# A change to a kernel

A Trainium2 kernel in raw Bass. Each change is traced through the code before it is run; then its result is given, and at the end why.

## The inputs

From the reference program:

~~~python
kernel_name = 'mk_adaln_ffn_d1_seqx_r2_74cfd7'
~~~

The reference program's inputs, by name, type and shape:

~~~text
x: float32 [16, 512, 512]
itok_B_0_6: int32 [16]
L0_cond_down_w: float32 [8, 512, 128]
L0_cond_down_b: float32 [8, 128]
L0_cond_up_w: float32 [8, 128, 512]
L0_cond_up_b: float32 [8, 512]
L0_cond_ln_g: float32 [8, 512]
L0_cond_ln_b: float32 [8, 512]
L0_ffn_w_gate: float32 [1536, 512]
L0_ffn_w_up: float32 [1536, 512]
L0_ffn_w_down: float32 [512, 1536]
~~~

## The kernel

This version passes the check below. Parts that the changes do not touch are left out, as marked.

~~~python
import concourse.bass as bass
from concourse import mybir
from contextlib import ExitStack
F32, F16, BF16 = mybir.dt.float32, mybir.dt.float16, mybir.dt.bfloat16
I16, U16, I32, U32 = mybir.dt.int16, mybir.dt.uint16, mybir.dt.int32, mybir.dt.uint32
ALU = mybir.AluOpType
ACT = mybir.ActivationFunctionType
AX = mybir.AxisListType
P = 128
B, S, H = 16, 512, 512
KB = 128
I = 1536
HK = H // P
ST = S // P
TILE = HK * S
NB = 4
CH = NB * S
# ... lines 18 to 20 left out
NSL = 4
NG = 3
GP = I // NG
BLK = 32
NS = I * H // BLK // P
LN_EPS = 1e-5
QA = 32767.0
QW = 7.0
TINY = 1e-12
SIGQ = 65536.0
TOPS = (256.0, 4096.0, 1024.0)
NEG_BOUND = 0.28
PARTS = 3
NSG = B // 2 * NG
HS = SL // 2
NUH = 2 * NSL
NU = 12
# ... lines 38 to 44 stand in the diff
    r_scr = nc.dram_tensor("r_scr", (2, P, NS), F32).ap()
    gate_scr = nc.dram_tensor("gate_scr", (NCH, P, CH), F32).ap()
    up_scr = nc.dram_tensor("up_scr", (NCH, P, CH), F32).ap()
    b_scr = nc.dram_tensor("b_scr", (upb.shape[0], PARTS, H), BF16).ap()
    g_scr = nc.dram_tensor("g_scr", (NCH, P, CH), I16).ap()
    wdn_scr = nc.dram_tensor("wdn_scr", (NU, P, 2 * MC), F16).ap()
    with ExitStack() as ctx:
        def sb(name, shape, dt):
            return ctx.enter_context(nc.sbuf_tensor(name, shape, dt))
        def sem(name):
            return ctx.enter_context(nc.semaphore(name))
        def pair(name):
            return [sem(name + "0"), sem(name + "1")]
        A0 = 4096 + B * TILE * 4
        AEND = A0 + 46080
        hmem = sb("hmem", [P, AEND // 4], F32)
        arena = hmem[:, A0 // 4:AEND // 4]
# ... lines 62 to 80 left out
        def carve(mem, at, cols_, dt):
            size = 2 if dt in (F16, I16, U16, BF16) else 4
            v = mem[:, at // 4:(at + cols_ * size) // 4]
            return v if dt == F32 else v.bitcast(dt)
        hq = hmem[:, 0:16384].bitcast(I16)
        def mem3(mem, at, a, b):
            return carve(mem, at, a * b, F32).rearrange("p (a b) -> p a b", a=a)
# ... lines 88 to 90 left out
        hT = [mem3(hmem, slot(b), HK, S) for b in range(B)]
        bias_rest = hmem[0:n_prof, slot(8) // 4:slot(8) // 4 + H]
        bias_part = hmem[0:n_prof, slot(8) // 4 + H:slot(8) // 4 + H + PARTS * H // 2].bitcast(BF16).rearrange(
            "p (a h) -> p a h", a=PARTS)
        wu_hi, wu_lo = [carve(hmem, 65536 + n * 24576, NSL * SL, F16).rearrange("p (a b) -> p a b", b=SL)
# ... lines 96 to 98 left out
        prep = [[carve(hmem, prep_at[p] + n * 3072, HS, F32) for n in range(3)] + [carve(hmem, prep_i[p], HS, I16)]
                for p in R2]
        mats = [carve(hmem, prep_at[p], MC, F32) for p in R2]
        unit_r, unit_s = [[carve(hmem, prep_at[p] + 3584 + n * 2048, UC, F32) for p in R2] for n in R2]
        unit_q = [carve(hmem, prep_i[p], UC, I16) for p in R2]
        unit_lo, unit_hi = [[carve(hmem, prep_at[p] + 3584 + n * 2048, MC, F16) for p in R2] for n in R2]
        def blocks_of(v):
            return v.rearrange("p (a c) -> p a c", c=P)
        def mat(p, n):
            return mats[p][:, n * P:(n + 1) * P]
        nat = [[carve(hmem, at + p * 8192, 2048, F32) for p in R3] for at in (slot(11), 65536)]
        part_16 = [carve(hmem, slot(15 - p), NB * H, F16) for p in R2]
        part_q = [w.bitcast(I16) for w in part_16]
# ... lines 112 to 116 left out
        def small(mem, at, m):
            return [carve(mem, at + k * m * NS * 4, m * NS, F32) for k in range(5)]
        nat_m, nat_s, nat_t, nat_r, nat_c = zip(small(hmem, slot(10), 1)[:3] + [carve(arena, 43008 + n * NS * 4, NS, F32) for n in R2], small(hmem, 90112, 2))
        xin = [mem3(arena, p * 8192, ST, H) for p in R4]
        wdn = [mem3(arena, 32768 + p * 2048, HK, KB) for p in R2]
        wdn.append(wgs[:, 0, 2048:3072].bitcast(F32).rearrange("p (a b) -> p a b", a=HK))
# ... lines 123 to 128 left out
        zsb = [carve(hmem, p * 2048, S, F32) for p in R2]
# ... lines 130 to 134 left out
        M0 = A0 + 1024
        m_place = {1: 0, 6: 1, 2: 2, 5: 3, 7: 4, 3: 5, 4: 6}
        def m_slot(n, cols_, dt):
            return carve(hmem, M0 + n * 4096, cols_, dt)
        m_hi = {k_: m_slot(n, 2 * S, F16) for k_, n in m_place.items()}
        m_lo = {k_: carve(hmem, M0 + n * 4096 + 2048, 2 * S, F16) for k_, n in m_place.items()}
        RAW0, RAW1 = M0 + 28672, M0 - 16384
        assert RAW0 + 16384 == AEND
        g_raw = [hmem[:, at // 4:at // 4 + 2 * CH].rearrange("p (g b n) -> p g b n", g=2, b=2) for at in (RAW0, RAW1)]
        t_first = [m_slot(m_place[3], 2 * S, F32), carve(hmem, 16384, 2 * S, F32)]
        t_next = [carve(hmem, 111616 + p * 4096, 2 * S, F32) for p in R2]
        a_hi = [m_slot(0, TILE, F16), m_slot(4, TILE, F16)]
        a_lo = [m_slot(1, TILE, F16), m_slot(5, TILE, F16)]
        raw = [carve(hmem, RAW0 + 8192, CH, F32), carve(hmem, RAW1, CH, F32)]
        gin = [m_slot(2, CH, F32), carve(hmem, RAW0, CH, F32)]
        su16 = carve(hmem, 114688, CH, U16)
        wgf = wgs[:, :, :].rearrange("p a b -> p (a b)").bitcast(F32)
        wg1, wg2 = wgf[:, 0:3072], wgf[:, 3072:6144]
        gg = [m_slot(6, CH, I16), carve(wg1, 8192, CH, I16)]
        up_abs = carve(wg1, 0, CH, F32)
        sig = carve(wg2, 0, CH, F32)
        gq = carve(wg2, 8192, CH, I16)
        gin2 = [carve(wgf, 24576 + p * 4096, CH, I16) for p in range(2)]
        pin2 = [carve(hmem, RAW1 + 8192, CH, F32), m_slot(0, CH, F32)]
        uq = [carve(wgf, 32768 + p * 4096, CH, I16) for p in range(2)]
        g_top, u_top = [carve(hmem, 49152 + p * 4096, CH, I16) for p in range(2)]
# ... lines 161 to 166 stand in the diff
        def o_both(n):
            return o_mem[n % 9].rearrange("p (v m) -> p v m", v=2)
        def t_both(p, c):
            return carve(hmem, 65536 + p * 24576 + c * 4096, CH, F16).rearrange("p (v m) -> p v m", v=2)
        xr = [mem3(hmem, M0 + 16384 + n * 4096, 2, S) for n in range(XR)]
        carry = [mem3(wgf, 16384, 2, S), mem3(hmem, 114688, 2, S)]
        wd_at = [77824 + 3584 * n for n in range(3)] + [102400 + 3584 * n for n in range(3)] + [3584 * n for n in range(6)]
        wd_third = [carve(hmem, wd_at[n], m * 2 * MC, F16).rearrange("p (u c) -> p u c", u=m) for n, m in ((0, 3), (3, 3), (6, 6))]
        wd_mat = {1: 4, 2: 2, 3: 6, 4: 0, 5: 1, 6: 3, 7: 5}
        def wd(e, g, k_, part):
            return carve(hmem, wd_at[2 * e + g] + part * 2 * MC + wd_mat[k_] * 2 * P, P, F16)
        psum = ctx.enter_context(nc.psum_tensor("psum", [P, 8, 512], F32))
        half = [psum[:, 4 * p:4 * p + 4, :] for p in range(2)]
        half1 = [h.rearrange("p a n -> p (a n)") for h in half]
        halves = [slice(q * CH // 2, (q + 1) * CH // 2) for q in range(2)]
        pz, py, ptr = 0, [1, 2, 3], 4
# ... lines 183 to 185 left out
        names = ("smax0 smax1 smax2 sall0 sall1 sall2 F0 F1 F2 Fi0 Fi1 Fi2 hm hma sh rh "
                 "gm gp gma gpa shg sg rg cq qf fsig fu fpos fm fma fsel sf rf cG sgn um uma shu su ru cu "
                 "om oma sfu so ro cO cD gap nb near mg mh").split()
        def k(n, w=1):
            a = names.index(n)
            return K[:, a:a + w]
        ids_in = sem("ids_in")
        const_ok = sem("const_ok")
        kstep = sem("kstep")
        nat_in, nat_red = [sem("nat_in%d" % p) for p in range(3)], sem("nat_red")
        bias_in, bias_step, bias_ok, bias_out = sem("bias_in"), sem("bias_step"), sem("bias_ok"), sem("bias_out")
        smax_ok, sall_ok = sem("smax_ok"), sem("sall_ok")
        scales_ok, scr_out = sem("scales_ok"), sem("scr_out")
        prep_in, prep_q, filler_ok = pair("prep_in"), sem("prep_q"), sem("filler_ok")
        part_f16, part_tr, part_hi_ok, part_evac = sem("part_f16"), sem("part_tr"), sem("part_hi_ok"), sem("part_evac")
        prep_w, prep_hi, prep_lo = sem("prep_w"), sem("prep_hi"), sem("prep_lo")
        in_t, in_z, in_c = [[sem("in_%s%d" % (v, p)) for p in range(4)] for v in "tzc"]
        in_x, in_y = [sem("in_x%d" % p) for p in R4], [sem("in_y%d" % p) for p in R2]
        z_done, z_act, y_done, y_added = sem("z_done"), sem("z_act"), sem("y_done"), sem("y_added")
        bn_done, ag_done, var_ok, rstd_ok = sem("bn_done"), sem("ag_done"), sem("var_ok"), sem("rstd_ok")
        shift_ok, yn_ok, yn_half_ok, tr_done, h_evac = sem("shift_ok"), sem("yn_ok"), sem("yn_half_ok"), sem("tr_done"), sem("h_evac")
        hmax_ok = sem("hmax_ok")
        hm_ok, hma_ok = sem("hm_ok"), sem("hma_ok")
        hq_ok, hqa_ok = sem("hq_ok"), sem("hqa_ok")
        t_ok, mh_ok, m_ok, m_own = sem("t_ok"), sem("mh_ok"), sem("m_ok"), sem("m_own")
        p_done = {n: sem("p_done%d" % n) for n in range(1, 8)}
        c1_ok, u2_ok, u4_ok = sem("c1_ok"), sem("u2_ok"), sem("u4_ok")
        c11_ok, c12_ok, c21_ok, c22_ok = sem("c11_ok"), sem("c12_ok"), sem("c21_ok"), sem("c22_ok")
        g_abs, g_stored, wdn_out, wdn_in = sem("g_abs"), pair("g_stored"), sem("wdn_out"), sem("wdn_in")
        gm_ok, gma_ok, fsig_ok, flag_ok = sem("gm_ok"), sem("gma_ok"), sem("fsig_ok"), sem("flag_ok")
        f_in, f_q, f_sig, f_u, f_f = pair("f_in"), sem("f_q"), sem("f_sig"), sem("f_u"), sem("f_f")
        f_red, f_max, f_all = sem("f_red"), sem("f_max"), sem("f_all")
        hi2_ok, split2_ok = sem("hi2_ok"), sem("split2_ok")
        u_mm, u_half_mm, u_evac, u_red, u_stored = sem("u_mm"), sem("u_half_mm"), pair("u_evac"), pair("u_red"), pair("u_stored")
        gin_in, gq_ok, sig_ok, su_ok = pair("gin_in"), sem("gq_ok"), sem("sig_ok"), sem("su_ok")
        gg_ok, gg_stored = sem("gg_ok"), pair("gg_stored")
        um_ok, uma_ok, top_ok, cu_ok, flag2_ok = sem("um_ok"), sem("uma_ok"), sem("top_ok"), sem("cu_ok"), sem("flag2_ok")
# ... lines 223 to 229 stand in the diff
        quant_at = {4 + 2 * p: p for p in range(NG)}
        values_at = {5 + 2 * p: p for p in range(NG)}
        lower_at = {6 + 2 * p: p for p in range(NG)}
# ... lines 233 to 239 stand in the diff
        m_order = (1, 6, 2, 5, 7, 3, 4)
        m_first = (1, 2, 6, 5, 7, 3, 4)
        def m_count(i, k_):
            return 7 * i + (m_order if i else m_first).index(k_) + 1
        def mh_count(i, k_):
            return 7 * i - 2 + m_order.index(k_) + 1 if i else m_first.index(k_) - 1
        def t_count(i, n):
            return 4 * i + n
        def used(i, c):
            return 2 * NSG + 4 * i + (1, 2, 4)[c]
        def ready(i, g):
            return 2 * NSG + 4 * i + 3 + g
        kinds = ("c11", "c22", "c12", "c21")
        pads = ("c11", "c21", "c22", "c12")
# ... lines 254 to 258 left out
        def quadrant(i, kh, u):
            at = (2 * i + u) * TILE + kh * TILE // 2
            return hq[:, at:at + TILE // 2]
        def wait(engine, semaphore, value):
            if not (isinstance(value, int) and value <= 0):
                engine.wait_ge(semaphore, value)
# ... lines 265 to 271 left out
        def _(sp):
# ... lines 273 to 302 left out
                sp.dma_start(bup[b % 2], b_scr[bass.ds(p, 1)].rearrange("a r n -> (a r) n")).then_inc(in_y[b % 2], 16)
            def load_x_in(b):
                sp.dma_start(xin[b % 4], x[b].rearrange("(t p) h -> p t h", p=P)).then_inc(in_x[b % 4], 16)
            def load_item(t):
                p = t % 2
                if t >= 2:
                    sp.wait_ge(prep_lo, NG + t - 1)
                if t >= NUH + 2:
                    spill_unit(t - 2 - NUH)
                    sp.wait_ge(wdn_out, 32 * (t - 1 - NUH))
                if t < NUH:
                    s, cs, (w, r, s_) = t // 2, slice(t % 2 * HS, (t % 2 + 1) * HS), prep[p][:3]
# ... lines 315 to 323 stand in the diff
                                     rows[s, q, cs].partition_broadcast(BLK)).then_inc(prep_in[p], 16)
            def spill_unit(d):
                for n, src in enumerate((unit_hi[d % 2], unit_lo[d % 2])):
                    sp.dma_start(wdn_scr[d][:, n * MC:(n + 1) * MC], src).then_inc(wdn_out, 16)
            load_xT(0)
            sp.wait_ge(ids_in, 16)
            load_wd(0)
            load_col(0)
            load_xT(1)
            load_wd(1)
            load_col(1)
            sp.wait_ge(bias_ok, 1)
# ... lines 336 to 345 left out
            for b in range(B):
# ... lines 347 to 359 left out
                if b + 3 < B:
                    wait(sp, tr_done, 4 * b)
                    load_x_in(b + 3)
                    wait(sp, h_evac, 4 * b)
# ... lines 364 to 370 left out
            def store_gate(n, u):
                i, part = n // NG, n % NG
                for done in ((c11_ok, c21_ok), (c12_ok, c22_ok))[u]:
                    sp.wait_ge(done, 2 * n + 2)
                sp.dma_start(gate_scr[(2 * i + u) * CPB + part].rearrange("p (g n) -> p g n", g=2),
                             g_raw[n % 2][:, :, u, :]).then_inc(g_stored[n % 2], 16)
            for n in range(NSG - 1):
                if n > 0:
                    store_gate(n - 1, 1)
                if n == 4:
                    sp.wait_ge(hqa_ok, len(quant_act))
                    load_blocks(1, 1)
                if n in (6, 7):
                    load_blocks(1, 2, ((0,), (1, 2))[n - 6])
                if n == 11:
# ... lines 386 to 397 stand in the diff
                sp.wait_ge(p_done[q], 2 * NSG)
            for p in range(2):
                sp.wait_ge(g_stored[p], 32)
            def load_gate(n, p, done):
                sp.dma_start(gin[p], gate_scr[bass.ds(n, 1)].rearrange("a p n -> p (a n)")).then_inc(done[p], 16)
            load_gate(0, 0, gin_in)
            sp.wait_ge(g_stored[0], 16 * NCH // 2)
            sp.wait_ge(g_abs, 4 * (NSG - 1))
            load_gate(1, 1, gin_in)
            store_gate(NSG - 1, 1)
            store_gate(NSG - 1, 0)
            sp.wait_ge(g_stored[1], 16 * NCH // 2)
            for d in (NU - 2, NU - 1):
                sp.wait_ge(prep_lo, NG + NUH + d + 1)
# ... lines 412 to 423 left out
                sp.wait_ge(f_q, NCH)
                load_gate(0, 0, f_in)
                load_gate(1, 1, f_in)
            def up_chunk(n, m, uses, last):
                store_raw(n, m, u_evac, up_scr, u_stored, uses)
                sp.wait_ge(gg_ok, n + 1)
                if not last:
                    load_gate(n + 2, m % 2, gin_in)
                sp.dma_start(g_scr[bass.ds(n, 1)].rearrange("a p n -> p (a n)"), gg[m % 2]).then_inc(gg_stored[m % 2], 16)
            sp.wait_ge(wdn_out, 32 * NU)
            for n in range(2):
                sp.dma_start(wd_third[n], wdn_scr[3 * n:3 * n + 3].rearrange("u p c -> p u c")).then_inc(wdn_in, 16)
# ... lines 436 to 450 stand in the diff
                sp.wait_ge(u_evac[1], NCH // 2 + q)
                sp.dma_start(up_scr[NCH - 1][:, halves[q]], raw[1][:, halves[q]]).then_inc(u_stored[1], 16)
            for p in range(2):
                sp.wait_ge(u_stored[p], 16 * (NCH // 2 + p))
                sp.wait_ge(gg_stored[p], 16 * NCH // 2)
            def load_top(n):
                sp.dma_start(p_top, up_scr[bass.ds(n, 1)].rearrange("a p n -> p (a n)")).then_inc(d_in, 16)
                sp.dma_start(g_top, g_scr[bass.ds(n, 1)].rearrange("a p n -> p (a n)")).then_inc(d_in, 16)
            sp.wait_ge(top_ok, 1)
            at = sp.value_load(top_at[0:1, 0:1], min_val=0, max_val=NCH - 1)
# ... lines 461 to 467 stand in the diff
                with sp.Fori(0, NCH) as i:
                    sp.wait_ge(d_prod, i + 2)
                    load_top(i)
            def load_x(i, kind):
                q = 4 * i + kinds.index(kind)
# ... lines 473 to 480 stand in the diff
                    load_x(0, "c21")
                if n == 4:
                    load_x(0, "c22")
                    load_x(0, "c12")
                if i > 0 and r == 2:
                    load_x(i, "c11")
                    load_x(i, "c22")
                if i > 0 and r == 3:
                    load_x(i, "c12")
                if i > 0 and r == 5:
                    load_x(i, "c21")
            for n in range(XR):
                sp.wait_ge(x_moved[n], 32 * len(range(n, NQ, XR)) + 16 * (n == (NQ - 1) % XR))
        @block.gpsimd
        def _(pool):
            RMAX = bass.bass_isa.ReduceOp.max
            nc.gpsimd.memset(ident[:, :], 0.0).then_inc(const_ok, 1)
            nc.gpsimd.memset(ones[:, :], 1.0).then_inc(const_ok, 1)
            pool.wait_ge(const_ok, 2)
            nc.gpsimd.affine_select(out=ident[:, :], in_=ident[:, :], compare_op=ALU.not_equal, fill=1.0,
                                    base=0, pattern=[[-1, P]], channel_multiplier=1).then_inc(const_ok, 1)
            pool.wait_ge(const_ok, 3)
            for n in range(5):
                nc.gpsimd.tensor_copy(signs[:, n, :], ident[:, :]).then_inc(const_ok, 1)
            nc.gpsimd.memset(signs[:, 5, :], 0.0).then_inc(const_ok, 1)
            def all_max(after, count, src, dst, done):
                pool.wait_ge(after, count)
                nc.gpsimd.partition_all_reduce(dst, src, P, RMAX).then_inc(done, 1)
# ... lines 509 to 522 left out
            def w_lower(t):
                if t >= NUH:
                    p, d = t % 2, t - NUH
                    pool.wait_ge(prep_w, NG + t + 1)
                    nc.gpsimd.tensor_tensor(mat(p, 1), mat(p, 6), mat(p, 0), ALU.add).then_inc(prep_s, 1)
                    nc.gpsimd.tensor_tensor(mat(p, 5), mat(p, 4), mat(p, 6), ALU.subtract).then_inc(prep_s, 1)
                    pool.wait_ge(prep_s, 4 * d + 1)
                    nc.gpsimd.tensor_tensor(mat(p, 3), mat(p, 1), mat(p, 4), ALU.subtract).then_inc(prep_s, 1)
                    pool.wait_ge(prep_s, 4 * d + 3)
                    nc.gpsimd.tensor_tensor(mat(p, 6), mat(p, 2), mat(p, 3), ALU.subtract).then_inc(prep_s, 1)
                    src, hi, lo = mats[p], unit_hi[p], unit_lo[p]
# ... lines 534 to 537 left out
            def rstd(b):
                pool.wait_ge(var_ok, b + 1)
                wait(pool, yn_ok, b - 1)
# ... lines 541 to 553 left out
            for t in range(NUH + NU):
# ... lines 555 to 562 left out
            def pad(i, kind):
                q = 4 * i + kinds.index(kind)
                pool.wait_ge(x_moved[q % XR], 32 * (q // XR) + 16)
                pool.wait_ge(d_copy, 6 * i + {"c11": 2, "c21": 4, "c22": 6, "c12": 6}[kind])
                nc.gpsimd.tensor_tensor(xr[q % XR], xr[q % XR], carry[kind == "c21"], ALU.add).then_inc(d_add, 1)
            for i in range(B // 2):
                pad(i, "c11")
                pad(i, "c21")
# ... lines 571 to 573 left out
        def _(act):
# ... lines 575 to 588 left out
            def w_upper_u(t):
                if t < NUH:
                    act.wait_ge(prep_w, NG + t + 1)
                    nc.scalar.activation(half_slice(wu_hi, t), prep[t % 2][0], ACT.Copy).then_inc(prep_hi, 1)
                else:
                    act.wait_ge(prep_s, 4 * (t - NUH) + 4)
                    nc.scalar.activation(unit_hi[t % 2], mats[t % 2], ACT.Copy).then_inc(prep_hi, 1)
            def relu(b):
                act.wait_ge(in_c[b % 4], 16 * (b // 4) + 16)
                act.wait_ge(z_done, b + 1)
                wait(act, y_done, 4 * b - 4)
# ... lines 600 to 629 left out
            def evac(n, m, uses, mm, red, stored, done):
                act.wait_ge(mm, n + 1)
                wait(act, red[m % 2], uses)
                wait(act, stored[m % 2], 16 * uses)
                nc.scalar.activation(raw[m % 2], half1[m % 2], ACT.Copy).then_inc(done[m % 2], 1)
            def upper_h(j, s):
                nc.scalar.activation(a_hi[s], hq[:, bass.ds(j * TILE, TILE)], ACT.Copy).then_inc(hi2_ok, 1)
            def quant_h(j):
# ... lines 638 to 643 left out
                wait(act, hqa_ok, quant_act.index(j))
# ... lines 645 to 664 left out
            def upper_m(i, k_):
                wait(act, p_done[k_], 6 * i)
                if k_ in (1, 2, 3):
                    if i == 0:
                        act.wait_ge(m_ok, m_count(0, 7))
                    src = quadrant(i, *{1: (0, 0), 2: (1, 0), 3: (1, 1)}[k_])
                    wait_hq(act, 2 * i + (k_ == 3))
                    nc.scalar.activation(m_hi[k_], src, ACT.Copy).then_inc(mh_ok, 1)
                else:
                    n = {5: 1, 6: 2, 7: 3, 4: 4}[k_]
                    act.wait_ge(t_ok, t_count(i, n))
                    src = (t_next if i else t_first)[(n - 1) % 2]
                    nc.scalar.activation(m_hi[k_], src, ACT.Copy, scale=0.25).then_inc(mh_ok, 1)
            for n in range(NSG):
                i, part = n // NG, n % NG
# ... lines 680 to 685 stand in the diff
                    quant_h(3)
                elif part == 0:
                    upper_m(i, 7)
                    upper_m(i, 3)
                elif part == 2 and n < NSG - 1:
                    upper_m(i + 1, 1)
                elif part == 2:
                    act.wait_ge(p_done[1], 2 * NSG)
                    upper_h(0, 0)
                u2_copy(n)
                if n == 0:
                    upper_m(0, 7)
                if part == 2 and n < NSG - 1:
                    upper_m(i + 1, 6)
                if n == 1:
                    quant_h(13)
                    quant_h(5)
                u4_copy(n)
                if n == 0:
                    upper_m(0, 3)
                if part == 0:
                    upper_m(i, 4)
                if part == 2 and n < NSG - 1:
                    upper_m(i + 1, 2)
                    upper_m(i + 1, 5)
# ... lines 711 to 717 stand in the diff
            act.wait_ge(gma_ok, 2)
            nc.scalar.activation(k("fsig"), k("qf"), ACT.Sigmoid).then_inc(fsig_ok, 1)
            act.wait_ge(flag_ok, 1)
            flag = act.value_load(flag_sb[0:1, 0:1], min_val=0, max_val=1)
            def gate_sigmoid(n, p, uses, arrived, qdone, u_free, g_free, sdone):
                act.wait_ge(arrived[p], 16 * uses + 16)
                wait(act, g_free, n)
                nc.scalar.activation(gq, gin[p], ACT.Identity, scale=k("cq")).then_inc(qdone, 1)
                act.wait_ge(qdone, n + 1)
                wait(act, u_free, n)
                nc.scalar.activation(sig, gq, ACT.Sigmoid, scale=k("sg")).then_inc(sdone, 1)
            with act.If(flag > 0):
                for p in range(2):
# ... lines 731 to 739 left out
            def up_chunk(n, m, uses):
# ... lines 741 to 743 left out
                wait(act, u_red[(m + 1) % 2], uses + m % 2)
# ... lines 745 to 753 left out
            for m in range(5):
                up_chunk(42 + m, m, 21 + m // 2)
            gate_sigmoid(NCH - 1, 1, NCH // 2 - 1, gin_in, gq_ok, su_ok, gg_ok, sig_ok)
            act.wait_ge(u_red[1], NCH // 2 - 1)
            act.wait_ge(u_stored[1], 16 * (NCH // 2 - 1))
            act.wait_ge(u_red[0], NCH // 2)
            for q, (products, count) in enumerate(((u_half_mm, NCH), (u_mm, NCH))):
                act.wait_ge(products, count)
                nc.scalar.activation(raw[1][:, halves[q]], half1[1][:, halves[q]], ACT.Copy).then_inc(u_evac[1], 1)
                act.wait_ge(u_evac[1], NCH // 2 + q)
                nc.scalar.activation(up_abs[:, halves[q]], raw[1][:, halves[q]], ACT.Abs).then_inc(up_abs_ok, 1)
            def quant_top(n):
# ... lines 766 to 772 stand in the diff
            act.wait_ge(gg_stored[0], 16 * NCH // 2)
            quant_up(0)
            for q in range(2):
                act.wait_ge(top_in[q], 32)
                nc.scalar.activation(u_top[:, halves[q]], p_top[:, halves[q]], ACT.Abs, scale=k("cu")).then_inc(d_uq, 1)
            quant_up(1)
            act.wait_ge(flag2_ok, 1)
            flag2 = act.value_load(flag2_sb[0:1, 0:1], min_val=0, max_val=1)
            with act.If(flag2 > 0):
                with act.Fori(0, NCH) as i:
                    quant_top(i)
            def store_out(i, kind):
                q = 4 * i + kinds.index(kind)
                act.wait_ge(d_out, q + 1)
                act.dma_start(quadrant_of(out, i, kind), xr[q % XR]).then_inc(x_moved[q % XR], 16)
            def upper_o(n):
# ... lines 789 to 796 left out
                act.wait_ge(e_oq, n + 1)
                hi = o_both(n)[:, 0, :]
                nc.scalar.activation(hi, uq[n % 3], ACT.Identity, scale=1.0 / 64.0, bias=k("mg")).then_inc(e_up, 1)
                act.wait_ge(e_up, n - 2)
                nc.scalar.activation(hi, hi, ACT.Identity, scale=16.0, bias=k("mh")).then_inc(e_hi, 1)
            def carry_out(i, n):
                k_ = (1, 6, 5)[n]
                if n == 0:
                    wait(act, d_add, 4 * i)
                if n == 1:
                    wait(act, d_add, 4 * i - 2)
# ... lines 808 to 821 left out
            for i in range(B // 2):
                n0, more = 6 * i + 6, i + 1 < B // 2
                if i > 0:
# ... lines 825 to 828 left out
                    store_out(i - 1, "c21")
# ... lines 830 to 861 left out
            for g in R2:
                act.wait_ge(d_out, NQ + g)
                act.dma_start(quadrant_of(out, B // 2 - 1, "c21")[:, g, :], xr[(NQ - 1) % XR][:, g, :]).then_inc(
                    x_moved[(NQ - 1) % XR], 16)
        @block.vector
        def _(dve):
# ... lines 868 to 894 left out
                for m in range(m0, m0 + ms):
                    link(V.tensor_scalar(k("F%d" % m), k("F%d" % m), TOPS[m], None, ALU.mult))
                    link(V.tensor_scalar(k("Fi%d" % m), k("Fi%d" % m), 1.0 / TOPS[m], None, ALU.mult))
                for m in range(ms):
                    last = V.tensor_scalar(sn[:, m * NS:(m + 1) * NS], sc[:, m * NS:(m + 1) * NS],
                                           k("F%d" % (m0 + m)), None, ALU.mult)
                last.then_inc(scales_ok, 1)
            def part_quant(p):
                scale = nat_r[0][:, p * 64:(p + 1) * 64].rearrange("p (i b) -> p i b", i=NB).unsqueeze(3)
                wait(dve, prep_w, p - 1)
                V.tensor_tensor(part_q[p % 2].rearrange("p (i b e) -> p i b e", i=NB, e=BLK),
                                nat[0][p].rearrange("p (i b e) -> p i b e", i=NB, e=BLK),
# ... lines 907 to 913 stand in the diff
                    pw = mats[p].rearrange("p (a c) -> p a c", c=P)[:, 0:7:2, :]
                    pr, ps_, pq = [blocks_of(v[p]) for v in (unit_r, unit_s, unit_q)]
                V.tensor_tensor(pq, pw, pr, ALU.mult).then_inc(prep_q, 1)
                dve.wait_ge(prep_q, NG + t + 1)
                V.tensor_tensor(pw, pq, ps_, ALU.mult).then_inc(prep_w, 1)
            def lower_round(p, kt):
                dve.wait_ge(part_hi_ok, 2 * p + kt + 1)
                hi, lo = [wgs[:, 2 * p + kt, n * 1792:(n + 1) * 1792].rearrange("p (q c) -> p q c", q=2) for n in range(2)]
                V.scalar_tensor_tensor(lo[:, :, 0:512], part_ps[0], 4.0, hi[:, :, 0:512], ALU.mult, ALU.subtract)
                V.scalar_tensor_tensor(lo[:, :, 512:896], part_ps[1], 1.0, hi[:, :, 512:896],
                                       ALU.mult, ALU.subtract).then_inc(part_evac, 1)
            V.memset(k("mg"), 1536.0)
            V.memset(k("mh"), -24576.0)
            V.memset(carve(hmem, 0, S, BF16), 0.0).then_inc(filler_ok, 1)
# ... lines 928 to 1008 left out
            def quant_h(j):
                wait(dve, hq_ok, quant_dve.index(j))
                V.tensor_scalar(hq[:, j * TILE:(j + 1) * TILE], hT[j].rearrange("p k n -> p (k n)"),
                                k("rh"), None, ALU.mult).then_inc(hq_ok, 1)
            def sums(n, product, copied, bank, at, copy_at, done, kind):
                for g in range(2):
# ... lines 1015 to 1018 left out
                    V.tensor_tensor_reduce(view[:, at * S:(at + 1) * S], bank[:, g, :], view[:, copy_at * S:(copy_at + 1) * S],
                                           1.0, 0.0, ALU.add, ALU.max, gpos[:, col_:col_ + 1]).then_inc(done, 1)
            def c11(n):
                sums(n, 2, c1_ok, z_bank, 0, 0, c11_ok, 0)
            def c21(n):
# ... lines 1024 to 1029 left out
            def largest(n, u):
                for done in ((c11_ok, c21_ok), (c12_ok, c22_ok))[u]:
                    dve.wait_ge(done, 2 * n + 2)
# ... lines 1033 to 1036 left out
            def combine(i, n):
# ... lines 1038 to 1051 left out
                if n < 3 and i > 0:
                    wait(dve, m_ok, m_count(i - 1, 7 if n == 1 else 4))
# ... lines 1054 to 1073 left out
            for n in range(NSG):
# ... lines 1075 to 1089 left out
                else:
                    c12(n - 1)
                    largest(n - 1, 1)
                    c21(n - 1)
# ... lines 1094 to 1099 left out
                        combine(i + 1, 1)
                        combine(i + 1, 2)
                    if part == 2 and n < NSG - 1:
                        lower_m(i + 1, 1)
                        lower_m(i + 1, 6)
                    if n == NSG - 1:
                        dve.wait_ge(p_done[6], 2 * NSG)
                        lower_h(0, 0)
                c11(n)
                if n in maxima_at:
                    for q in maxima_at[n]:
                        block_maxima(1, q // 3, q % 3)
                if n == 8:
# ... lines 1113 to 1121 stand in the diff
                elif part == 0:
                    lower_m(i, 4)
                if part == 2 and n < NSG - 1:
                    lower_m(i + 1, 2)
                    lower_m(i + 1, 5)
                    combine(i + 1, 3)
            c12(NSG - 1)
            largest(NSG - 1, 1)
            c21(NSG - 1)
            largest(NSG - 1, 0)
            dve.wait_ge(g_abs, 4 * NSG)
            V.tensor_reduce(k("gm"), gabs[:, :], AX.X, ALU.max)
            V.tensor_reduce(k("gp"), gpos[:, :], AX.X, ALU.max).then_inc(gm_ok, 1)
            dve.wait_ge(p_done[3], 2 * NSG)
# ... lines 1136 to 1155 left out
            with dve.If(flag > 0):
                def gate_max(n):
                    sig_u(n, f_sig, f_u)
                    wait(dve, f_red, n)
# ... lines 1160 to 1175 left out
            def up_chunk(n, m, uses):
                h = m % 2
                sig_u(n, sig_ok, su_ok)
                wait(dve, gg_stored[h], 16 * uses)
# ... lines 1180 to 1245 left out
                                    apply_absolute_value=True).then_inc(d_red, 1)
                    dve.wait_ge(d_red, n + 1)
                dve.wait_ge(d_prod, 2)
                with dve.Fori(0, NCH) as i:
                    product(i)
                V.tensor_reduce(omax[:, NCH:NCH + 1], omax[:, 0:NCH], AX.X, ALU.max).then_inc(d_red, 1)
                dve.wait_ge(d_red, NCH + 1)
            dve.wait_ge(d_prod, 2)
            V.tensor_tensor(k("om"), omax[:, NCH:NCH + 1], omax[:, NCH + 1:NCH + 2], ALU.max).then_inc(om_ok, 1)
            dve.wait_ge(oma_ok, 1)
            link(V.tensor_tensor(k("om"), k("oma"), k("sfu"), ALU.mult))
            link(V.tensor_scalar(k("so"), k("om"), 1.0 / QA, TINY, ALU.mult, ALU.max))
            link(V.reciprocal(k("ro"), k("so")))
# ... lines 1259 to 1276 stand in the diff
                    else:
                        link(quant)
                    link(V.tensor_scalar(hi, q, 1.0 / 64.0, 1536.0, ALU.mult, ALU.add))
                    upper = V.tensor_scalar(hi, hi, 16.0, -24576.0, ALU.mult, ALU.add)
                    if at_end:
                        upper.then_inc(e_hi, 1)
                        dve.wait_ge(e_hi, n + 1)
                    else:
                        link(upper)
                    V.scalar_tensor_tensor(lo, q, 0.25, hi, ALU.mult, ALU.subtract).then_inc(e_split if at_end else e_first, 1)
            def combine_o(i, n, c):
                chain, other = t_both(i % 2, c), t_both(1 - i % 2, c)
# ... lines 1289 to 1292 left out
                if n in (1, 3):
                    dve.wait_ge(e_split, 6 * i + 3 + c + 1)
# ... lines 1295 to 1305 left out
            def result(i, kind, parts=(slice(0, 2),)):
                q = 4 * i + kinds.index(kind)
                bank, k_ = {"c11": (z_bank, 2), "c22": (y_bank, 7), "c12": (w_bank, 3), "c21": (y_bank, 4)}[kind]
                dve.wait_ge(d_add, 4 * i + pads.index(kind) + 1)
                for g in parts:
                    dve.wait_ge(p_done[k_], ready(i, g.stop - 1))
                    V.scalar_tensor_tensor(xr[q % XR][:, g, :], bank[:, g, :], k("cD"), xr[q % XR][:, g, :],
# ... lines 1313 to 1315 left out
            whole_o(2, [slice(0, CH)])
# ... lines 1317 to 1345 left out
            for i in range(1, B // 2):
# ... lines 1347 to 1352 left out
                result(i - 1, "c21")
# ... lines 1354 to 1380 left out
            result(B // 2 - 1, "c21", [slice(0, 1), slice(1, 2)])
        @block.tensor
        def _(pe):
            T = nc.tensor
            def z_mm(b):
                pe.wait_ge(in_t[b % 4], 16 * (b // 4) + 16)
                pe.wait_ge(in_z[wd_place(b)], 16 * ((b + 1) // 2 if b > 2 else 1))
                if b != 1:
                    wait(pe, z_act, b)
# ... lines 1390 to 1393 left out
            def y_mm(b):
# ... lines 1395 to 1397 left out
                for t in range(ST):
                    wait(pe, y_added, 4 * b + t - 2)
# ... lines 1400 to 1403 left out
            def transposes(b):
                pe.wait_ge(yn_ok, b + 1)
                for kt in range(HK):
                    wait(pe, h_evac, 4 * b + kt - 3)
# ... lines 1408 to 1434 left out
            for _ in range(12):
                keep_busy(py[0], carve(hmem, 0, P, BF16), carve(hmem, 0, S, BF16))
# ... lines 1437 to 1455 left out
            def ffn(w_hi, w_lo, split, evac, done, earlier, half_done):
                def pair_of_batches(i):
                    for u in range(2):
                        pe.wait_ge(split, 2 * i + u + 1)
                        for c in range(CPB):
                            m = CPB * u + c
                            wait(pe, evac[m % 2], 3 * i + m // 2)
                            if isinstance(i, int) and m < 2:
                                for copied in earlier[m]:
                                    pe.wait_ge(copied, 2 * NSG)
                            for o in range(NB):
                                cs = (c * NB + o) * P
                                for kt in range(HK):
                                    hi = w_hi[:, kt, cs:cs + P]
                                    lo = w_lo[:, kt, cs:cs + P]
# ... lines 1471 to 1476 left out
                            last.then_inc(done, 1)
# ... lines 1478 to 1484 left out
            def product(n, k_):
                i, part = n // NG, n % NG
                mat = {4: 0, 5: 1, 6: 2, 7: 3, 2: 4, 3: 5, 1: 6}[k_]
# ... lines 1488 to 1490 left out
                for g in range(2):
                    now, past = 2 * n + g + 1, 2 * n + g - 1
                    if k_ == 1:
                        wait(pe, u4_ok, past)
# ... lines 1495 to 1498 left out
                    if k_ == 7:
                        wait(pe, c21_ok, past)
                    if k_ == 4:
                        pe.wait_ge(c22_ok, now)
                    if k_ == 2:
                        wait(pe, c11_ok, past)
                    if k_ == 3:
                        wait(pe, c12_ok, past)
                    for kt in range(2):
                        at = g * 896 + mat * P
                        hi, lo = [wgs[:, 2 * part + kt, at + v:at + v + P] for v in (0, 1792)]
# ... lines 1510 to 1515 left out
            for n in range(NSG):
                for k_ in (1, 2, 6, 5, 7, 3) if n == 0 else (1, 4, 6, 2, 5, 7, 3):
                    product(n - 1 if k_ == 4 else n, k_)
            product(NSG - 1, 4)
            pe.wait_ge(prep_lo, NG + NUH)
# ... lines 1521 to 1530 left out
            def down_step(i, k_, c):
                if k_ in (1, 2, 3):
                    n, off = 6 * i + 3 * (k_ == 3) + c, 0 if k_ == 1 else CH // 2
                    if k_ == 1 and n < 2:
                        pe.wait_ge(e_first, n + 1)
                    else:
                        pe.wait_ge(e_split, n + 1)
                    src = o_both(n)[:, :, off:off + CH // 2]
# ... lines 1539 to 1543 left out
                for g in R2:
                    if c == 0:
                        if k_ == 1:
                            wait(pe, d_copy, 6 * i - 1 + g)
# ... lines 1548 to 1553 left out
                        if k_ in (2, 3, 7) and i > 0:
                            pe.wait_ge(d_out, out_count(i - 1, {2: "c11", 3: "c12", 7: "c21"}[k_]))
# ... lines 1556 to 1625 left out
~~~

## The check

Each version is built for the chip and then run in the instruction-level simulator with its race detector on. The run must end, and the outputs must be finite and agree with the reference within bounds. A version can fail by a data race, a semaphore race, a deadlock, NaN or inf, wrong values, a read of memory that it has not written, or a refusal by the build. The simulator fills memory that was never written with NaN and refuses most reads of bytes that still belong to an earlier tile.

## Change 1, to the kernel above

~~~diff
--- before.py
+++ after.py
@@ -38,7 +38,7 @@
 UC = 4 * P
 MC = 7 * P
 NQ = 2 * B
-XR = 7
+XR = 6
 MARGIN = -36000.0
 def adaln_ffn(nc, x, xT, ids, wd_dn, wu_dn, upb, cols, wnat, wtr, out):
     s_scr = nc.dram_tensor("s_scr", (2, P, NS), F32).ap()
@@ -161,6 +161,7 @@
         p_top = carve(hmem, 57344, CH, F32)
         prod = m_slot(4, CH, F32)
         uq.append(carve(wgf, 20480, CH, I16))
+        gin2.append(carve(hmem, M0 + 16384 + XR * 4096, CH, I16))
         o_mem = [carve(hmem, 24576 + n * 8192, 2 * CH, F16) for n in range(5)] + \
                 [carve(wgf, n * 8192, 2 * CH, F16) for n in range(2)] + \
                 [carve(hmem, at, 2 * CH, F16) for at in (RAW1, M0 + 8192)]
@@ -223,7 +224,8 @@
         up_abs_ok, u_rmax = sem("up_abs_ok"), sem("u_rmax")
         top_in, d_in, d_uq, d_prod, d_red = pair("top_in"), sem("d_in"), sem("d_uq"), sem("d_prod"), sem("d_red")
         om_ok, oma_ok = sem("om_ok"), sem("oma_ok")
-        e_in, e_uq, e_oq, e_hi, e_split, e_first = pair("e_in"), sem("e_uq"), sem("e_oq"), sem("e_hi"), sem("e_split"), sem("e_first")
+        e_in, e_pin = [sem("e_in%d" % n) for n in range(3)], pair("e_pin")
+        e_uq, e_oq, e_hi, e_split, e_first = sem("e_uq"), sem("e_oq"), sem("e_hi"), sem("e_split"), sem("e_first")
         e_up, d_t, d_copy, d_add, d_out = sem("e_up"), sem("d_t"), sem("d_copy"), sem("d_add"), sem("d_out")
         x_moved = [sem("x_moved%d" % n) for n in range(XR)]
         prep_s = sem("prep_s")
@@ -233,7 +235,13 @@
         round_at = {8 + r: (r // 2, r % 2) for r in range(2 * NG)}
         quant_dve, quant_act = (0, 2, 6, 14), (1, 3, 7, 15, 13, 5, 12, 4, 8, 9, 10, 11)
         items_at = {12 + 3 * n + c: t for n in range(2) for c, t in enumerate(((4 * n,), (4 * n + 1, 4 * n + 2), (4 * n + 3,)))}
-        items_at.update({18 + n: (NUH + 2 * n, NUH + 2 * n + 1) for n in range(6)})
+        items_at[17] = (NUH - 1, NUH)
+        items_at.update({18 + n: (NUH + 2 * n + 1, NUH + 2 * n + 2) for n in range(5)})
+        items_at[NSG - 1] = (NUH + NU - 1,)
+        def early_items(n):
+            return items_at.get(n, ())[:1]
+        def late_items(n):
+            return items_at.get(n, ())[1:]
         def half_slice(w, h):
             return w[:, h // 2, h % 2 * HS:(h % 2 + 1) * HS]
         maxima_at = {4: (0, 1), 5: (2,), 6: (3,), 7: (4, 5)}
@@ -315,9 +323,7 @@
                     sp.dma_start(w, wtr[s][:, cs]).then_inc(prep_in[p], 16)
                 else:
                     s, cs, r, s_ = NSL + (t - NUH) // 3, slice((t - NUH) % 3 * UC, ((t - NUH) % 3 + 1) * UC), unit_r[p], unit_s[p]
-                    for n in range(4):
-                        at = cs.start + n * P
-                        sp.dma_start(mat(p, 2 * n), wtr[s][:, at:at + P]).then_inc(prep_in[p], 16)
+                    sp.dma_start(blocks_of(mats[p])[:, 0:7:2, :], blocks_of(wtr[s][:, cs])).then_inc(prep_in[p], 16)
                 for dst, rows in ((r, r_rows), (s_, s_rows)):
                     for q in range(4):
                         sp.dma_start(dst[32 * q:32 * q + 32, :],
@@ -386,12 +392,14 @@
                     spill_scales()
                     load_item(0)
                     load_item(1)
-                for t in items_at.get(n - 1, ()):
+                for t in early_items(n - 1):
                     load_item(t + 2)
                 if n > 0:
                     store_gate(n - 1, 0)
+                for t in late_items(n - 1):
+                    load_item(t + 2)
             store_gate(NSG - 2, 1)
-            for t in items_at[NSG - 2]:
+            for t in early_items(NSG - 2):
                 load_item(t + 2)
             store_gate(NSG - 2, 0)
             for q in (2, 5):
@@ -436,15 +444,17 @@
             with sp.Fori(0, B // 2 - 1) as i:
                 for m in range(6):
                     up_chunk(6 * i + m, m, 3 * i + m // 2, False)
-            def load_gu(n, p, done):
-                sp.dma_start(gin2[p], g_scr[n]).then_inc(done[p], 16)
-                sp.dma_start(pin2[p], up_scr[n]).then_inc(done[p], 16)
+            def load_up(n):
+                sp.dma_start(pin2[n % 2], up_scr[n]).then_inc(e_pin[n % 2], 16)
+            def load_gate_product(n):
+                sp.dma_start(gin2[n % 3], g_scr[n]).then_inc(e_in[n % 3], 16)
             sp.wait_ge(split2_ok, 6)
             sp.dma_start(wd_third[2], wdn_scr[6:NU].rearrange("u p c -> p u c")).then_inc(wdn_in, 16)
             for m in range(5):
                 up_chunk(42 + m, m, 21 + m // 2, m >= 4)
             sp.wait_ge(gq_ok, NCH)
-            load_gu(0, 0, e_in)
+            load_gate_product(0)
+            load_up(0)
             sp.wait_ge(gg_ok, NCH)
             sp.dma_start(g_scr[NCH - 1], gg[1]).then_inc(gg_stored[1], 16)
             for q in range(2):
@@ -461,7 +471,8 @@
             for q in range(2):
                 for dst, scr in ((p_top, up_scr), (g_top, g_scr)):
                     sp.dma_start(dst[:, halves[q]], scr[bass.ds(at, 1), :, halves[q]].rearrange("a p n -> p (a n)")).then_inc(top_in[q], 16)
-            load_gu(1, 1, e_in)
+            load_gate_product(1)
+            load_up(1)
             sp.wait_ge(flag2_ok, 1)
             flag2 = sp.value_load(flag2_sb[0:1, 0:1], min_val=0, max_val=1)
             with sp.If(flag2 > 0):
@@ -473,8 +484,10 @@
                 wait(sp, x_moved[q % XR], 32 * (q // XR))
                 sp.dma_start(xr[q % XR], quadrant_of(xT, i, kind)).then_inc(x_moved[q % XR], 16)
             for n in range(2, NCH):
-                sp.wait_ge(e_oq, n - 1)
-                load_gu(n, n % 2, e_in)
+                sp.wait_ge(e_uq, n - 1)
+                load_up(n)
+                wait(sp, e_oq, n - 2)
+                load_gate_product(n)
                 i, r = n // 6, n % 6
                 if n == 2:
                     load_x(0, "c11")
@@ -680,6 +693,8 @@
                 if n == 0:
                     quant_h(1)
                 first_copy(n)
+                for t in late_items(n - 1):
+                    w_upper_u(t)
                 if n == 0:
                     upper_m(0, 6)
                     upper_m(0, 5)
@@ -711,7 +726,7 @@
                 if n < 4:
                     for j in ((7, 15), (12, 4), (8, 9), (10, 11))[n]:
                         quant_h(j)
-                for t in items_at.get(n, ()):
+                for t in early_items(n):
                     w_upper_u(t)
             act.wait_ge(p_done[7], 2 * NSG)
             upper_h(1, 1)
@@ -766,7 +781,7 @@
                 act.wait_ge(d_in, 32 * n + 32)
                 nc.scalar.activation(u_top, p_top, ACT.Identity, scale=k("cu")).then_inc(d_uq, 1)
             def quant_up(n):
-                act.wait_ge(e_in[n % 2], 32 * (n // 2) + 32)
+                act.wait_ge(e_pin[n % 2], 16 * (n // 2) + 16)
                 wait(act, e_split, n - 2)
                 nc.scalar.activation(uq[n % 3], pin2[n % 2], ACT.Identity, scale=k("cu")).then_inc(e_uq, 1)
             act.wait_ge(cu_ok, 1)
@@ -907,7 +922,7 @@
                                 scale.to_broadcast([P, NB, H // BLK, BLK]), ALU.mult).then_inc(prep_q, 1)
             def w_quant_u(t):
                 p = t % 2
-                dve.wait_ge(prep_in[p], 144 * min(t // 2 + 1, NUH // 2) + 192 * max(t // 2 + 1 - NUH // 2, 0))
+                dve.wait_ge(prep_in[p], 144 * (t // 2) + 144)
                 if t < NUH:
                     pw, pr, ps_, pq = prep[p]
                 else:
@@ -1113,9 +1128,11 @@
                     scales_first(1, 1, 2, 9)
                 if n == 10:
                     scales_second(1, 1, 2)
-                for t in items_at.get(n, ()):
+                for t in early_items(n):
                     w_quant_u(t)
                 c22(n)
+                for t in late_items(n):
+                    w_quant_u(t)
                 if n == 0:
                     lower_m(0, 4)
                     quant_h(14)
@@ -1259,18 +1276,20 @@
             link(V.tensor_tensor(k("cO"), k("sfu"), k("ro"), ALU.mult))
             link(V.scalar_tensor_tensor(k("cD"), k("so"), 4.0, k("Fi2"), ALU.mult, ALU.mult))
             def quant_o(n):
+                dve.wait_ge(e_in[n % 3], 16 * (n // 3) + 16)
                 dve.wait_ge(e_uq, n + 1)
-                V.scalar_tensor_tensor(uq[n % 3], gin2[n % 2], k("cO"), uq[n % 3], ALU.mult, ALU.mult).then_inc(e_oq, 1)
+                V.scalar_tensor_tensor(uq[n % 3], gin2[n % 3], k("cO"), uq[n % 3], ALU.mult, ALU.mult).then_inc(e_oq, 1)
             def lower_o(n):
                 dve.wait_ge(e_hi, n + 1)
                 V.scalar_tensor_tensor(o_both(n)[:, 1, :], uq[n % 3], 0.25, o_both(n)[:, 0, :],
                                        ALU.mult, ALU.subtract).then_inc(e_split, 1)
             def whole_o(n, parts):
+                dve.wait_ge(e_in[n % 3], 16)
                 dve.wait_ge(e_uq, n + 1)
                 for v in parts:
                     q, hi, lo = uq[n % 3][:, v], o_both(n)[:, 0, v], o_both(n)[:, 1, v]
                     at_end = v.stop == CH
-                    quant = V.scalar_tensor_tensor(q, gin2[n % 2][:, v], k("cO"), q, ALU.mult, ALU.mult)
+                    quant = V.scalar_tensor_tensor(q, gin2[n % 3][:, v], k("cO"), q, ALU.mult, ALU.mult)
                     if at_end:
                         quant.then_inc(e_oq, 1)
                         dve.wait_ge(e_oq, n + 1)
~~~

### Trace

1. Hunks, in diff order.
 - `XR = 6` (was 7): count of `xr` slots and of `x_moved` semaphores.
 - `gin2.append(carve(hmem, M0 + 16384 + XR * 4096, ...))`: a third gate-product buffer.
 - `e_in` becomes three semaphores; a new pair `e_pin` is added.
 - `items_at` is reshuffled; `early_items` and `late_items` are added.
 - `load_item`: four unit DMAs become one.
 - SP gate loop: early loads stay before `store_gate(n - 1, 0)`, late loads follow it.
 - `load_gu` splits into `load_up` and `load_gate_product`; the SP tail waits on `e_uq` and `e_oq`.
 - ACT: late `w_upper_u` moves behind the next `first_copy`; `quant_up` waits on `e_pin`.
 - DVE: the `prep_in` count changes, late `w_quant_u` follows `c22(n)`, and `quant_o`/`whole_o` wait on `e_in` and index `gin2[n % 3]`.

2. Does the new buffer fit? CH = 2048 and I16 gives 4096 bytes. It starts at M0+40960 and ends at M0+45056. M0 = A0+1024, so the end is A0+46080 = AEND. `xr[5]` covers M0+36864 to M0+40960. It is exactly the old seventh slot, inside the tensor and clear of the six remaining slots.

3. Who else holds these bytes? RAW0 = M0+28672, so they are RAW0+12288 to RAW0+16384, the upper half of `raw[0]`. The first new write is `load_gate_product(2)`, in the tail. Chunk 46 is the last user of `raw[0]`. SP passes `sp.wait_ge(u_stored[p], 16 * (NCH // 2 + p))` before the top loads, so that store has landed. The DVE read of chunk 46 is behind `act.wait_ge(u_red[0], NCH // 2)`, which precedes the last evacuation; SP later waits `top_ok` and `flag2_ok`, and that last evacuation precedes the last up-chunk's store. `prod` is M0+16384 to M0+24576, disjoint. `o_mem`'s `M0 + 8192` entry ends at M0+16384, disjoint. No stale user is found.

4. Semaphore number: e_in 2 to 3, e_pin +2, x_moved −1, a net +2. The names printed total about 153, under the 256 which the Trainium skill's overview states.

5. The new items, with NUH = 8, NU = 12, NSG = 24: 12:(0), 13:(1,2), 14:(3), 15:(4), 16:(5,6), 17:(7,8), 18:(9,10), 19:(11,12), 20:(13,14), 21:(15,16), 22:(17,18), 23:(19). All of 0..19 appear once, in order.
 ACT runs early(n) at the end of step n and late(n) in step n+1 after `first_copy`. Late 18 runs in step 23, then 19, so the order stays monotone and nothing is dropped.
 SP loads 0 and 1 at n = 11, then t+2. After the loop, early(22) = 17 loads 19; late(22) = 18 would be 20, which does not exist and is rightly not loaded.

6. Can the wait cycle close on itself? First late trip: item 2 on DVE step 13 is loaded from early(12) at SP trip 13. Item 4 comes from late(13) at SP trip 14, and needs item 2 lowered, which ACT reaches in step 14 behind `first_copy(14)`; DVE needs item 4 only in step 15.
 Middle: DVE step 17 needs item 8 after `c22(17)`. SP loads it at trip 17 after `store_gate(16, 0)`, whose `c11` and `c21` of 16 precede it on DVE; item 6 is lowered after ACT `first_copy(17)`.
 Step 18: item 9 comes from early(17), behind `store_gate(17, 1)`, whose `c12(17)` DVE issues at the start of step 18. Item 10 comes from late(17) and needs item 8, whose `prep_w` came in DVE step 17.
 Last: item 19 in DVE step 23 needs `store_gate(22, 1)`, so `c12(22)`, earlier in step 23. Each trip has its producer earlier on every printed queue.

7. Spills: `load_item(10)` does `spill_unit(0)` after `prep_lo` for item 8, then waits `wdn_out` 32. The last load spills d = 9; d = 10 and 11 follow after their own `prep_lo` waits. Twelve spills, 32*NU reached.

8. The merged DMA: destination `blocks_of(mats[p])[:, 0:7:2, :]` is [128, 4, 128], blocks 0, 2, 4, 6, the same as `mat(p, 2 * n)`. The source 512 columns form [128, 4, 128]. Later steps stay inside the partition row, as the DMA rules ask. Count: 16 + 8*16 = 144 for halves and units alike, so `144 * (t // 2) + 144` is right for t = 0 (144) and t = 19 (1440).

9. `pin2`: `load_up(n)` overwrites what `quant_up(n-2)` read. `sp.wait_ge(e_uq, n - 1)` means that activation completed. `e_pin` values: n = 2 expects 32, and its load is issued only after the first 16 was consumed, so increments of two flights do not mix.

10. `gin2`: `load_gate_product(n)` overwrites the reader n−3; `wait(sp, e_oq, n - 2)` covers chunk n−3. n = 2 skips the wait and writes the fresh third buffer. Readers: `whole_o` waits 16 for its printed chunk 2; `quant_o(3)` waits `16 * (3 // 3) + 16` = 32, and n = 47 waits 256, which is 16 loads. DVE formerly got this order through `e_uq`; it now has its own wait.

11. `uq` reuse: `wait(act, e_split, n - 2)` is unchanged and independent of gin2.

12. The six `xr` slots. q = 4i+kind waits for the store of q−6. `load_x(i, "c12")` at n = 6i+3 now waits for the store of (i−1, c11), formerly (i−2, c21). `load_x(i, "c21")` at n = 6i+5 now waits for (i−1, c22), formerly (i−1, c11). `x_moved` sums are generic: the tail term marks slot 31 % 6 = 1, whose q = 31 has the split store. Race-free by the wait.

13. Could that stall SP forever? SP has by then issued chunk 6i+5, and only 6i+6 onward is held back. ACT's loop i−1 handles chunks from 6i up, and chunk 6i+6 is loop i's `n0`. A cycle needs ACT to ask for `quant_up(6i+6)` or later before `store_out(i - 1, "c22")`. The placement of that store and of the `quant_up` calls is left out (808-821, 825-861). `result(i - 1, "c21")` stands early in DVE's loop i, and it comes after c22 on bank y. This fits but is not proved.

14. Weighing: no printed access is unordered, counts agree, and buffers close. The riskiest new access is `load_gate_product(2)` into old `raw[0]` bytes, closed by the `u_stored` wait. The residue is the tighter `xr` ring, which could only deadlock. The forecast is a pass.

Verdict before the run: it passes the check (chance of passing: 72 in 100).

### Result

The version failed with a data race.

~~~text
RaceCondition: Single-core race (core 0)
WRITE(hmem) without proper synchronization with prior op WRITE(hmem) that updates x_moved0 to 16, but this WRITE only waited on x_moved0 >= 0. The prior op is SDMA packets on HWDGE queue of SP (qSPDynamicHW) engines 0,1,2,3,4,5,6,7,8,9,10,11,12,13,14,15 (#522 on engine 0).
Prior Instruction I-1562 :  SP DMACopy out=[dt.float32@hmem_set+38144:[[45312, 128], [512, 2], [1, 512]]] in=[dt.float32@xT_in_set:[[512, 128], [65536, 2], [1, 512]]] queue=qSPDynamicHW mode=Copy oob_is_err=True cce_op=AluOpType.bypass single_packet=False ant_dge_precooked=True  update:S[x_moved0]+=16
Current Instruction I-6173 : DVE TENSOR_TENSOR_REDUCE_MULT_MAX wait:S[d_uq]>=1 out=[dt.float32@hmem_set+38144:[[45312, 128], [1, 1024]], dt.float32@omax_set+48:[[50, 128], [1, 1]]] in=[dt.int16@hmem_set+24576:[[90624, 128], [1, 1024]], dt.int16@hmem_set+26624:[[90624, 128], [1, 1024]], 0, 1] isa_opcode=174 verify=True op_name=TENSOR_TENSOR_REDUCE_MULT_MAX rd1_en=True subdim=0 shape=CustomDveShape.TTSS imm2=0.0 row=2 perf_max=0 stateful=False 
~~~

## Trying a fix

The DMA I-1562 is SP's `load_x(0, "c11")`: it writes 1024 floats of `xr[0]` and adds 16 to `x_moved0`. The DVE instruction I-6173 waits on `d_uq >= 1` and writes the same 1024 floats, the first half of `prod`. Both start at M0 + 16384 = 152576 bytes, float 38144. Before the change, trip n = 2 waited `e_oq` 1, which follows every product on DVE. Now `wait(sp, e_oq, n - 2)` asks 0 and is skipped, and `e_uq` 1 says only that ACT read chunk 0. `load_x`'s own wait is also 0. The first x load thus needs `e_oq` 1 again. `d_prod` 2 would miss the `flag2` loop's last product. A wait just before `load_x` keeps both earlier loads early. `xr[1]`, over `prod`'s second half, loads at n = 4 behind `e_oq` 2.

~~~diff
--- before.py
+++ after.py
@@ -491,4 +491,5 @@
                 i, r = n // 6, n % 6
                 if n == 2:
+                    sp.wait_ge(e_oq, 1)
                     load_x(0, "c11")
                     load_x(0, "c21")
~~~

Count 1 of `e_oq` follows all products, so `xr[0]` is written after `prod` is finished with, whether or not `flag2` is set. Chunk 0 needs only loads that SP issued before this wait, so no cycle closes there. The other first loads into `xr` lie on bytes released by earlier waits. What remains is the six-slot ring, whose stores stand in left-out lines and could still deadlock. A pass is likelier. Chance of passing: 83 in 100.

The patched version deadlocked.

~~~text
DeadlockException: Deadlock detected!
simulate(): machine quiescent with 41 timeline(s) still parked — deadlock:
  core 0 I-11358: parked on DeviceAcquire { device: Engine { engine: PE, component: WAIT_STAGE }, role: OTHER, parts: DeviceParts { mask: 65535, mode: 0 } }
  core 0 I-11358: parked on SemWait { wait: SyncWait { sync_type: semaphore, id: 243, ant_name: Some("d_copy"), wait_mode: sem_ge_imm, wait_value: Some(9), wait_reg: None }, receive_overhead_ns: 29 }
  core 0 I-11359: parked on DeviceAcquire { device: Engine { engine: PE, component: WAIT_STAGE }, role: OTHER, parts: DeviceParts { mask: 65535, mode: 0 } }
  core 0 I-11360: parked on DeviceAcquire { device: Engine { engine: PE, component: WAIT_STAGE }, role: OTHER, parts: DeviceParts { mask: 65535, mode: 0 } }
[cut]
~~~

### A second try, on top of the first

The race is gone; a deadlock that it hid now shows. PE waits for `d_copy` 9. With six copies per i, that is likely the first half of `carry_out(1, 1)`, held on ACT. The message is cut and names no SP wait; `XR = 6` is the likely source. `load_x` waits for the store of q-6, formerly q-7, and SP issues no later chunk until it lands. Trip 14 now wants (0, c21), formerly trip 15; trip 15 wants (1, c11), formerly trip 17; trip 17 wants (1, c22), formerly trip 20. If ACT needs a held chunk before that store, the cycle closes. The repair returns each store wait to its former trip: `c22` at 6i+3, `c12` at 6i+5, `c21` at 6i+8, the last `c21` after the loop. Seven slots would cover the third gate buffer.

~~~diff
--- before.py
+++ after.py
@@ -497,11 +497,13 @@
                     load_x(0, "c22")
                     load_x(0, "c12")
+                if i > 1 and r == 2:
+                    load_x(i - 1, "c21")
                 if i > 0 and r == 2:
                     load_x(i, "c11")
+                if i > 0 and r == 3:
                     load_x(i, "c22")
-                if i > 0 and r == 3:
+                if i > 0 and r == 5:
                     load_x(i, "c12")
-                if i > 0 and r == 5:
-                    load_x(i, "c21")
+            load_x(B // 2 - 1, "c21")
             for n in range(XR):
                 sp.wait_ge(x_moved[n], 32 * len(range(n, NQ, XR)) + 16 * (n == (NQ - 1) % XR))
~~~

No trip now waits for a store that the seven-slot kernel did not already wait for by that trip, and chunk loads wait for no more than before. All 32 quadrants still load once, and each slot keeps its order. The new risk is on the consumer side: `pad(i, "c21")` and the pads behind it wait for trip 6i+8, which needs `quant_up(6i+6)`. ACT likely reaches that early in its loop i, so a pass is favoured. Chance of passing: 77 in 100.

The patched version passed the check.

The run confirms both cures under the check; the patched version was not run on a chip. It keeps the third gate buffer and the six slots. The second try guessed at left-out ACT lines, and no run shows which held load closed the cycle or tests the `c22`, `c12` and `c21` moves alone. Given up is earliness: for i ≥ 1 `c22` loads one trip later, `c12` two and `c21` three, the last `c21` after the loop.

## Why change 1 failed

The rule is the message's: writes to the same bytes from two queues need an order made by a wait, direct or through a chain of waits. Formerly SP's wait for `e_oq` 1 gave it, because that increment needs `k("cO")`, computed after `dve.wait_ge(d_prod, 2)`.

A run on the chip could go wrong too: the Trainium skill's page "Trainium Architecture — The Big Picture" calls unsynchronised concurrent access to the same memory a real hazard, and DVE can overwrite the loaded input that `pad` and `result` later read.

The second fault has its own rule: a queue that blocks on a store must already have issued every load of its own that the store depends on. With one slot fewer, each load that reuses a slot waits for a store one place later in the ring's order.

The trace in hindsight. Step 12 went wrong. It called the ring "Race-free by the wait", but for q = 0 `wait(sp, x_moved[q % XR], 32 * (q // XR))` has the value 0 and emits nothing. It checked reuse between `xr` loads only, not the earlier tenant of the slot.

Step 3 had placed `prod`, yet compared it only with the new third `gin2` buffer. Step 10 noticed that n = 2 skips the `e_oq` wait and excused it for `gin2` alone; the x loads that follow in the same trip lost that wait too.

Listing what the removed `sp.wait_ge(e_oq, n - 1)` had ordered, with `prod` and `xr` side by side, would have shown the overlap. Step 14's "no printed access is unordered" was therefore false; it named the wrong access as riskiest, and saw only a deadlock as residue.

That residue was real: the first patched run deadlocked. Step 13 weighed only the `c21` load. When `load_x(i, "c12")` waits at n = 6i+3, SP has issued chunks only up to 6i+3, so chunks 6i+4 and 6i+5, which the step itself gives to ACT's loop i−1, are held back too. Steps 12 and 13 also did not list `load_x(i, "c22")`, which from i = 2 on waits at n = 6i+2 for the store of (i−2, c21), formerly (i−2, c12).

To carry over. When a wait in a loop is replaced or loosened, list every later instruction on that queue that relied on it, not only the load beside it. For the first use of each ring slot, whose own wait is 0, look up which earlier buffer shares those bytes. When a ring loses a slot, recount for each load which store it now waits for and what that wait holds back.
